# FFN token selection moved to split float32r matmuls, with the split operands sharing SBUF with the expert block-diagonal buffer

A Trainium2 kernel in raw Bass, reviewed for correctness before it was run.

## The reference

~~~python
import numpy as np
import jax
import jax.numpy as jnp
def _softmax(x, axis=-1):
    return jax.nn.softmax(x, axis=axis)
def _gelu(x):
    return jax.nn.gelu(x, approximate=True)
def _silu(x):
    return jax.nn.silu(x)
def _sigmoid(x):
    return jax.nn.sigmoid(x)
def _layernorm(x, axis=-1, eps=1e-05):
    m = jnp.mean(x, axis=axis, keepdims=True)
    v = jnp.var(x, axis=axis, keepdims=True)
    return (x - m) / jnp.sqrt(v + eps)
def _scatter_add(tgt, idx, src, axis=0):
    return tgt.at[idx].add(src)
def _segment_sum(src, seg, n):
    return jax.ops.segment_sum(src, seg, n)
kernel_name = 'mk_adj_ffn_d1_adj_r2_1f863c'
def setup_inputs(seed: int=0):
    np.random.seed(seed)
    _w = jnp.asarray
    def _rec_inputs():
        import jax
        import jax.numpy as jnp
        _gk = jax.random.key(seed)
        x = -0.0002928 + 1 * jax.random.normal(jax.random.fold_in(_gk, 1), (32, 256, 256), jnp.float32)
        _a = jax.random.bernoulli(jax.random.fold_in(_gk, 2), 0.0625, (256, 256))
        adj = _a.astype(jnp.int32)
        return (x, adj)
    x, adj = _rec_inputs()
    def _L0_gnn_setup():
        import jax, jax.numpy as jnp
        import numpy as np
        D_MODEL = 256
        NUM_HEADS = 8
        D_HEAD = D_MODEL // NUM_HEADS
        B, N = (4, 1024)
        key = jax.random.key(seed)
        ks = jax.random.split(key, 10)
        s = 1.0 / np.sqrt(D_MODEL)
        inp = {'h': jax.random.normal(ks[0], (B, N, D_MODEL), dtype=jnp.float32), 'adj': jax.random.randint(ks[1], (N, N), 0, 2, dtype=jnp.int32), 'Wq': jax.random.uniform(ks[2], (D_MODEL, D_MODEL), jnp.float32, -s, s), 'bq': jax.random.uniform(ks[3], (D_MODEL,), jnp.float32, -s, s), 'Wk': jax.random.uniform(ks[4], (D_MODEL, D_MODEL), jnp.float32, -s, s), 'bk': jax.random.uniform(ks[5], (D_MODEL,), jnp.float32, -s, s), 'Wv': jax.random.uniform(ks[6], (D_MODEL, D_MODEL), jnp.float32, -s, s), 'bv': jax.random.uniform(ks[7], (D_MODEL,), jnp.float32, -s, s), 'Wo': jax.random.uniform(ks[8], (D_MODEL, D_MODEL), jnp.float32, -s, s), 'bo': jax.random.uniform(ks[9], (D_MODEL,), jnp.float32, -s, s)}
        return inp
    _L0_gnn_all = _L0_gnn_setup()
    _L0_gnn_in = {k: v for k, v in _L0_gnn_all.items() if k in ('Wq', 'bq', 'Wk', 'bk', 'Wv', 'bv', 'Wo', 'bo')}
    del _L0_gnn_all
    def _L0_ffn_setup():
        import jax, jax.numpy as jnp
        import numpy as np
        NEXPERTS = 16
        key = jax.random.key(seed)
        k1, k2, k3, k4 = jax.random.split(key, 4)
        B, S, D = (4, 1024, 256)
        E, Sets, F = (16, 4, 32)
        scale = 0.02
        return {'x': jax.random.normal(k1, (B, S, D), dtype=jnp.float32), 'controller': jax.random.normal(k2, (D, E, Sets), dtype=jnp.float32) * scale, 'f1': jax.random.normal(k3, (D, E, Sets, F), dtype=jnp.float32) * scale, 'f2': jax.random.normal(k4, (E, Sets, F, D), dtype=jnp.float32) * scale}
    _L0_ffn_all = _L0_ffn_setup()
    _L0_ffn_in = {k: v for k, v in _L0_ffn_all.items() if k in ('controller', 'f1', 'f2')}
    del _L0_ffn_all
    return {'x': x, 'adj': adj, 'L0_gnn_Wq': _L0_gnn_in['Wq'], 'L0_gnn_bq': _L0_gnn_in['bq'], 'L0_gnn_Wk': _L0_gnn_in['Wk'], 'L0_gnn_bk': _L0_gnn_in['bk'], 'L0_gnn_Wv': _L0_gnn_in['Wv'], 'L0_gnn_bv': _L0_gnn_in['bv'], 'L0_gnn_Wo': _L0_gnn_in['Wo'], 'L0_gnn_bo': _L0_gnn_in['bo'], 'L0_ffn_controller': _L0_ffn_in['controller'], 'L0_ffn_f1': _L0_ffn_in['f1'], 'L0_ffn_f2': _L0_ffn_in['f2']}
def reference(x, adj, L0_gnn_Wq, L0_gnn_bq, L0_gnn_Wk, L0_gnn_bk, L0_gnn_Wv, L0_gnn_bv, L0_gnn_Wo, L0_gnn_bo, L0_ffn_controller, L0_ffn_f1, L0_ffn_f2):
    import jax
    import jax.numpy as jnp
    def _L0_gnn_ref(h, adj, Wq, bq, Wk, bk, Wv, bv, Wo, bo):
        import jax, jax.numpy as jnp
        import numpy as np
        D_MODEL = 256
        NUM_HEADS = 8
        D_HEAD = D_MODEL // NUM_HEADS
        B, N = (4, 1024)
        b, n, _ = h.shape
        def split_heads(x):
            return x.reshape(b, n, NUM_HEADS, D_HEAD).transpose(0, 2, 1, 3)
        q = split_heads(h @ Wq.T + bq)
        k = split_heads(h @ Wk.T + bk)
        v = split_heads(h @ Wv.T + bv)
        scale = 1.0 / np.sqrt(D_HEAD)
        scores = jnp.einsum('bhqd,bhkd->bhqk', q, k) * scale
        mask = (adj == 0)[None, None, :, :]
        scores = jnp.where(mask, -jnp.inf, scores)
        attn = jax.nn.softmax(scores, axis=-1)
        out = jnp.einsum('bhqk,bhkd->bhqd', attn, v)
        out = out.transpose(0, 2, 1, 3).reshape(b, n, D_MODEL)
        return out @ Wo.T + bo
    def _L0_ffn_ref(x, controller, f1, f2):
        import jax, jax.numpy as jnp
        import numpy as np
        NEXPERTS = 16
        B, S, D = x.shape
        t = NEXPERTS
        grouped = x.reshape(B, S // t, t, D)
        cont_logits = jnp.einsum('bgtd,des->bgtes', grouped, controller)
        tie = jnp.linspace(0.0, 1e-06, t, dtype=x.dtype).reshape(t, 1, 1)
        cont_logits = cont_logits + tie
        cont_perm = (cont_logits == jnp.max(cont_logits, axis=-3, keepdims=True)).astype(x.dtype)
        intermediate = jnp.einsum('bgtd,desf->bgtesf', grouped, f1)
        inner = jnp.einsum('bgtesf,bgtes->bgesf', intermediate, cont_perm)
        inner = jax.nn.relu(inner)
        inter2 = jnp.einsum('bgesf,esfd->bgesd', inner, f2)
        result = jnp.einsum('bgesd,bgtes->bgtd', inter2, cont_perm)
        return result.reshape(B, S, D)
    x = x + _L0_gnn_ref(_layernorm(x, axis=-1), adj, L0_gnn_Wq, L0_gnn_bq, L0_gnn_Wk, L0_gnn_bk, L0_gnn_Wv, L0_gnn_bv, L0_gnn_Wo, L0_gnn_bo)
    x = x + _L0_ffn_ref(_layernorm(x, axis=-1), L0_ffn_controller, L0_ffn_f1, L0_ffn_f2)
    return x
_drawn_inputs = setup_inputs
def setup_inputs(seed=0):
    import zlib
    import numpy as np
    out = dict(_drawn_inputs(seed))
    spreads = {}
    factors = {'L0_gnn_bq': 28.886, 'L0_gnn_bk': 64.0, 'L0_gnn_bv': 2.804}
    for name, (base, spread) in spreads.items():
        noise = np.random.default_rng([zlib.crc32(name.encode()), seed]).standard_normal(out[name].shape)
        drawn = base * np.exp(spread * noise) if base else spread * noise
        out[name] = jnp.asarray(drawn.astype(out[name].dtype))
    for name, factor in factors.items():
        out[name] = (out[name] * factor).astype(out[name].dtype)
    return out
~~~

## The kernel before

This version passed the check below.

Parts that the change does not touch are left out, as marked.

~~~python
from contextlib import ExitStack
import numpy as np
import concourse.bass as bass
from concourse import mybir
F32 = mybir.dt.float32
F32R = mybir.dt.float32r
BF16 = mybir.dt.bfloat16
I32 = mybir.dt.int32
ALU = mybir.AluOpType
ACT = mybir.ActivationFunctionType
AX = mybir.AxisListType
P = 128
HEADS = 8
EPS = 1e-5
MASKED = -3.0e38
T = 16
def gnn_moe_kernel(nc, x, adj, Wq, bq, Wk, bk, Wv, bv, Wo, bo, controller, f1, f2, out):
    B, N, D = x.shape
    DH = D // HEADS
    KT = D // P
    QT = N // P
    G = HEADS * DH // P
    HPG = P // DH
    PAIRS = HEADS // 2
    SCALE = float(1.0 / np.sqrt(DH))
    TILES = B * N // P
    ES = controller.shape[1] * controller.shape[2]
    F = f1.shape[3]
    CT = 16
    CHUNKS = TILES // CT
    UT = 4
    UNITS = CT // UT
    GPT = P // T
    CG = CT * GPT
    CP = CG // 2
    QUADS = ES // 4
    assert D == 2 * P and N == 2 * P and DH == 32 and ES == 64 and F == 32 and CG == P and B % 4 == 0
    scratch = nc.dram_tensor("scratch", (CHUNKS * CG, ES * D), F32, kind="Internal").ap()
# ... lines 39 to 47 left out
    with ExitStack() as ctx:
        def sb(name, shape, dt=F32):
            return ctx.enter_context(nc.sbuf_tensor(name, shape, dt))
        def sem(name):
            return ctx.enter_context(nc.semaphore(name))
# ... lines 53 to 73 left out
        floor = (nc.sbuf_base + 31) // 32 * 32
        at = [floor]
        def place(name, shape, dt=F32):
            v = nc.alloc_sbuf_tensor_at(name, shape, dt, offset=at[0])
            at[0] += int(np.prod(shape[1:])) * (2 if dt == BF16 else 4)
            return v
        parts = place("parts", [P, 4, G, N], F32R)
        stack = place("stack", [P, 2, HPG, 2, G * N], F32R)
        PTs = place("PTs", [P, HEADS, QT * N])
        Ps = place("Ps", [P, 2, QT, 2, N])
        WT = place("WT", [P, 4, KT, D])
        Vs = place("Vs", [P, 2, QT, D])
        hT = place("hT", [P, KT, N])
        rexp = place("rexp", [P, QT, D])
        rbc = place("rbc", [P, G, N])
        hn = place("hn", [P, QT, D])
        OT = place("OT", [P, G, N])
        bob = place("bob", [P, 2, D])
        maskb = place("maskb", [P, QT, 2, N], BF16)
        attention_end = at[0]
        bvx = Ps[:, 0, 0, :, 0:P]
        wtmp = PTs[:, 0:4, :].rearrange("p h (a d) -> p (h a) d", a=2)
        adjs = PTs[:, 4, :].bitcast(I32).rearrange("p (t k) -> p t k", t=QT)
        adjf = PTs[:, 5, :].rearrange("p (t k) -> p t k", t=QT)
        at[0] = floor
        XS = place("XS", [P, KT, ES, CG])
        h2 = place("h2", [P, 2, UT, D])
        h2T = place("h2T", [P, KT, UT * P])
        LT = h2T[:, 0, :]
        permT = place("permT", [P, CT * P])
        stage = place("stage", [P, 2, 4, D])
        XRlast = nc.alloc_sbuf_tensor_at("XRlast", [P, CT, 4, D], F32, offset=floor)
        XR = stage
        assert at[0] >= attention_end
        one = place("one", [P, 2, UT * P])
        permBD = place("permBD", [P, 2, 2, 4, P])
        innerBD = place("innerBD", [P, 2, 4, 4, 32])
        assert at[0] <= nc.sbuf_usable_end
        bank = [ctx.enter_context(nc.psum_tensor(f"bank{i}", [P, 512], F32)) for i in range(8)]
        S = bank[0:3]
        PTb = bank[4:6]
        Ob = bank[6]
        M = (bank[7], bank[3])
        w_in = sem("w_in")
        ffn_in = sem("ffn_in")
        x_in = [sem("x_in0"), sem("x_in1")]
        consts = sem("consts")
        zeroed = sem("zeroed")
        setup_dve = sem("setup_dve")
        wt_ready = sem("wt_ready")
        wt_saved = sem("wt_saved")
        dve_chain = sem("dve_chain")
        act_chain = sem("act_chain")
        ln_done = sem("ln_done")
# ... lines 128 to 138 left out
        max_done = sem("max_done")
        exp_done = sem("exp_done")
        pt_ready = sem("pt_ready")
        pt_dve = sem("pt_dve")
        pt_act = sem("pt_act")
        pv_ready = sem("pv_ready")
        rexp_done = sem("rexp_done")
        rbc_ready, rbc_saved = sem("rbc_ready"), sem("rbc_saved")
        onorm_done = sem("onorm_done")
        wo_ready = sem("wo_ready")
        res_done = sem("res_done")
        h2_done = sem("h2_done")
        h2T_ready, h2T_saved = sem("h2T_ready"), sem("h2T_saved")
        log_ready, perm_done = sem("log_ready"), sem("perm_done")
        pbt_ready = sem("pbt_ready")
        pbd_dve, pbd_act = sem("pbd_dve"), sem("pbd_act")
        sel_ready = sem("sel_ready")
        sel_dve, sel_act = sem("sel_dve"), sem("sel_act")
        kept = sem("kept")
        in_ready = sem("in_ready")
        in_dve, in_act = sem("in_dve"), sem("in_act")
        f2_ready = sem("f2_ready")
        st_dve, st_act = sem("st_dve"), sem("st_act")
        moved = [sem("moved0"), sem("moved1")]
        gathered = [sem("gathered0"), sem("gathered1")]
        sc_ready = sem("sc_ready")
        fin_done = sem("fin_done")
        out_done = sem("out_done")
        block = ctx.enter_context(nc.Block())
        def in_loop(n):
            return not isinstance(n, int)
        def batches(eng, body):
            body(0, 0, False)
            body(1, 1, False)
            with eng.Fori(1, B // 2 - 1) as i:
                for par in range(2):
                    body(i * 2 + par, par, False)
            body(B - 2, 0, False)
            body(B - 1, 1, True)
        def xbatch(v, b):
            return v[:, b * QT:b * QT + QT, :] if isinstance(b, int) else v[:, bass.ds(b * QT, QT), :]
        def xtile(i):
            return X1[:, i, :] if isinstance(i, int) else X1[:, bass.ds(i, 1), :].rearrange("p o d -> p (o d)")
        def prev(b):
            return b - 1
        def copy_selected(copy, u, m):
            t, k = divmod(m, 2)
            tile = u * UT + t
            src = bank[4 + (8 * u + m) % 3][:, :].rearrange("p (g e) -> p g e", e=ES)
            return copy(XS[:, k, :, GPT * tile:GPT * tile + GPT].rearrange("p e g -> p g e"), src)
        def one_hot_block(half, j):
            r = slice(32 * j, 32 * j + 32)
            return (permBD[r, half, :, j, :],
                    bank[3][r, half * 2 * P:(half + 1) * 2 * P].rearrange("p (t e) -> p t e", t=2))
        def out_bank(s):
            return bank[(7, 0, 1, 2)[s % 4]]
        def inner_block(q, j):
            r = slice(32 * j, 32 * j + 32)
            return innerBD[r, q % 2, :, j, :], bank[q % 2][r, 0:CG].rearrange("p (g i) -> p g i", g=4)
        @block.sync
        def _(sp):
# ... lines 200 to 225 left out
            sp.dma_start(f1s[:, :, :, :], f1.rearrange("(t p) e s f -> p t (e s) f", p=P)).then_inc(ffn_in, 16)
            for half in range(2):
                sp.dma_start(ctl[:, :, half, :], controller.rearrange("(t p) e s -> p t (e s)", p=P)).then_inc(ffn_in, 16)
            sp.dma_start(f2s[:, :, :], f2.rearrange("e s f d -> (e s f) d").rearrange("(q p) d -> p q d", p=P))\
              .then_inc(ffn_in, 16)
# ... lines 231 to 260 left out
            for m in moved:
                sp.wait_ge(m, CHUNKS * (QUADS // 2) * 64)
            for i in range(4):
                rows = slice((CHUNKS - 1) * CG + 4 * GPT * i, (CHUNKS - 1) * CG + 4 * GPT * (i + 1))
                sp.dma_start(XRlast[:, 4 * i:4 * i + 4, :, :].rearrange("p t j d -> p (t j) d"),
                             scratch[rows, :].rearrange("(c two) (e d) -> (two e) c d", two=2, d=D))\
                    .then_inc(last_in[i], 16)
            for s in range(CT // 2):
                store(CHUNKS - 1, s)
            sp.wait_ge(out_done, CHUNKS * (CT // 2) * 16)
        @block.gpsimd
        def _(pool):
            nc.gpsimd.memset(ident[:, :], 0.0).then_inc(consts, 1)
            nc.gpsimd.memset(identb[:, :], 0.0).then_inc(consts, 1)
            pool.wait_ge(consts, 2)
            for m in (ident, identb):
                nc.gpsimd.affine_select(out=m[:, :], in_=m[:, :], compare_op=ALU.not_equal, fill=1.0, base=0,
                                        pattern=[[-1, P]], channel_multiplier=1).then_inc(consts, 1)
            nc.gpsimd.memset(permBD[:, :, :, :, :], 0.0).then_inc(zeroed, 1)
            nc.gpsimd.memset(innerBD[:, :, :, :, :], 0.0).then_inc(zeroed, 1)
            nc.gpsimd.memset(one[:, :, :], 0.0).then_inc(zeroed, 1)
            values = np.linspace(0.0, 1e-6, T).astype(np.float32)
            for t in range(T):
                nc.gpsimd.memset(tie[:, 0, t:t + 1], float(values[t])).then_inc(zeroed, 1)
            pool.wait_ge(bias_done, 1)
            def add_bo(b, par, last):
                pool.wait_ge(ln_done, b + 1)
                xb = xbatch(X1, b)
                nc.gpsimd.tensor_tensor(xb, xb, bob[:, :, :], ALU.add).then_inc(bo_added, 1)
            batches(pool, add_bo)
            def keep(c, u):
                n = c * UNITS + u
                pool.wait_ge(perm_done, n + 1)
                if in_loop(c) or (c - 1) * (CT // 2) + 2 * u + 2 > 0:
                    pool.wait_ge(sc_ready, (c - 1) * (CT // 2) + 2 * u + 2)
                nc.gpsimd.tensor_tensor(permT[:, u * UT * P:(u + 1) * UT * P], one[:, u % 2, :], one[:, u % 2, :],
                                        ALU.mult).then_inc(kept, 1)
            for u in range(UNITS):
                keep(0, u)
            with pool.Fori(1, CHUNKS) as c:
                for u in range(UNITS):
                    keep(c, u)
        @block.tensor
        def _(pe):
            pe.wait_ge(consts, 4)
            pe.wait_ge(w_in, 16 * 9)
            for k in range(4):
                for ob in range(KT):
                    for ib in range(KT):
                        last = nc.tensor.transpose(bank[k][:, ib * D + ob * P:ib * D + ob * P + P],
                                                   wtmp[:, 2 * k + ob, ib * P:ib * P + P], ident[:, :])
                last.then_inc(wt_ready, 1)
            pe.wait_ge(wt_saved, 4)
            pe.wait_ge(setup_dve, 2)
            for k in range(KT):
                last = nc.tensor.matmul(bank[4][:, 0:D], bvx[:, k, :], WT[:, 3, k, :], start=(k == 0), stop=(k == KT - 1))
            last.then_inc(bias_ready, 1)
            pe.wait_ge(bias_done, 1)
            def h_transpose(b):
                pe.wait_ge(ln_done, b + 1)
                if in_loop(b) or b > 0:
                    pe.wait_ge(v_saved, b)
                for t in range(QT):
                    for k in range(KT):
                        last = nc.tensor.transpose(M[0][:, k * N + t * P:k * N + t * P + P],
                                                   hn[:, t, k * P:k * P + P], ident[:, :])
                last.then_inc(hT_ready, 1)
            def project(w, m, ready):
                for g in range(G):
                    for k in range(KT):
                        last = nc.tensor.matmul(m[:, g * N:g * N + N], WT[:, w, k, g * P:g * P + P], hT[:, k, :],
                                                start=(k == 0), stop=(k == KT - 1))
                last.then_inc(ready, 1)
# ... lines 334 to 345 left out
            def v_project(b):
                pe.wait_ge(k_saved, b + 1)
                for t in range(QT):
                    for k in range(KT):
                        last = nc.tensor.matmul(M[0][:, t * D:t * D + D], hT[:, k, t * P:t * P + P], WT[:, 2, k, :],
                                                start=(k == 0), stop=(k == KT - 1))
                last.then_inc(v_ready, 1)
            def scores(b, par, pr):
                if pr < 2:
                    pe.wait_ge(stacked[par][pr], 128 * (b // 2 + 1) if isinstance(b, int) else (b - par) * 64 + 128)
                for t in range(QT):
# ... lines 357 to 360 left out
                    s = S[n % 3]
                    nc.tensor.matmul(s[:, :], identb[:, :], maskb[:, t, :, :], start=True, stop=False)
                    for h in range(2):
                        g, j = divmod(2 * pr + h, HPG)
                        last = nc.tensor.matmul(s[:, h * N:h * N + N], stack[:, par, j, 0, g * N + t * P:g * N + t * P + P],
                                                stack[:, par, j, 1, g * N:g * N + N], start=False, stop=(h == 1))
                    last.then_inc(s_ready, 1)
            def p_transpose(b, par, pr):
                pe.wait_ge(exp_done, b * 8 + 2 * pr + 2)
                for h, copied in ((2 * pr, pt_dve), (2 * pr + 1, pt_act)):
                    if in_loop(b) or b * 4 + pr > 0:
                        pe.wait_ge(copied, b * 4 + pr)
                    for k in range(QT):
                        for t in range(QT):
                            last = nc.tensor.transpose(PTb[h % 2][:, k * N + t * P:k * N + t * P + P],
                                                       Ps[:, pr % 2, t, h % 2, k * P:k * P + P], ident[:, :])
                    last.then_inc(pt_ready, 1)
            def pv(b, par, g):
# ... lines 379 to 384 left out
                for k in range(QT):
                    for j in range(HPG):
                        h = g * HPG + j
                        last = nc.tensor.matmul(Ob[32 * j:32 * j + 32, g * N:g * N + N],
                                                Vs[:, par, k, h * DH:h * DH + DH], PTs[:, h, k * N:k * N + N],
                                                start=(k == 0), stop=(k == QT - 1))
                last.then_inc(pv_ready, 1)
            def r_transpose(b, last):
# ... lines 393 to 398 left out
                for g in range(G):
                    for t in range(QT):
                        last = nc.tensor.transpose(M[1][:, g * N + t * P:g * N + t * P + P],
                                                   rexp[:, t, g * P:g * P + P], ident[:, :])
                last.then_inc(rbc_ready, 1)
            def o_project(b):
                pe.wait_ge(onorm_done, b + 1)
                pe.wait_ge(rbc_saved, b + 1)
                for t in range(QT):
                    for g in range(G):
                        last = nc.tensor.matmul(M[1][:, t * D:t * D + D], OT[:, g, t * P:t * P + P], WT[:, 3, g, :],
                                                start=(g == 0), stop=(g == G - 1))
                last.then_inc(wo_ready, 1)
# ... lines 412 to 429 left out
                p_transpose(b, par, 0)
                if not last:
                    v_project(b + 1)
                scores(b, par, 2)
                p_transpose(b, par, 1)
                if not first:
                    o_project(prev(b))
                scores(b, par, 3)
                p_transpose(b, par, 2)
                if not late:
                    h_transpose(b + 2)
                pv(b, par, 0)
                p_transpose(b, par, 3)
            batches(pe, batch)
            pv(B - 1, 1, 1)
            r_transpose(B - 1, True)
            o_project(B - 1)
            pe.wait_ge(ffn_in, 16 * 4)
            pe.wait_ge(zeroed, 3 + T)
            pe.wait_ge(res_done, B)
            def unit_transpose(n, par):
                pe.wait_ge(h2_done, n + 1)
                for k in range(KT):
                    for t in range(UT):
                        last = nc.tensor.transpose(bank[k][:, t * P:t * P + P],
                                                   h2[:, par, t, k * P:k * P + P], ident[:, :])
                last.then_inc(h2T_ready, 1)
            def logits(n):
                pe.wait_ge(h2T_saved, n + 1)
                if in_loop(n) or n > 0:
                    pe.wait_ge(perm_done, n)
                for k in range(KT):
                    last = nc.tensor.matmul(bank[2][:, :], ctl[:, k, :, :], h2T[:, k, :],
                                            start=(k == 0), stop=(k == KT - 1))
                last.then_inc(log_ready, 1)
            def one_hot_transpose(n, par):
                pe.wait_ge(perm_done, n + 1)
                if in_loop(n) or 2 * n > 0:
                    pe.wait_ge(pbd_dve, 2 * n)
                if in_loop(n) or 2 * n > 0:
                    pe.wait_ge(pbd_act, 2 * n)
                for t in range(UT):
                    last = nc.tensor.transpose(bank[3][:, t * P:t * P + P],
                                               one[:, par, t * P:t * P + P], ident[:, :])
                last.then_inc(pbt_ready, 1)
            def select(c, u, t):
                n = c * UNITS + u
                half = t // 2
                pe.wait_ge(pbd_dve, 2 * n + half + 1)
                pe.wait_ge(pbd_act, 2 * n + half + 1)
                for k in range(KT):
                    m = 8 * u + 2 * t + k
                    if m >= 3:
                        o = m - 3
                        pe.wait_ge(sel_act if o % 2 else sel_dve, c * 4 * UNITS + o // 2 + 1)
                    elif m == 0:
                        if in_loop(c) or c * QUADS > 0:
                            pe.wait_ge(st_dve, c * QUADS)
                        if in_loop(c) or c * QUADS > 0:
                            pe.wait_ge(st_act, c * QUADS)
                    nc.tensor.matmul(bank[4 + m % 3][:, :], h2[:, u % 2, t, k * P:k * P + P],
                                     permBD[:, half, t % 2, :, :], start=True, stop=True).then_inc(sel_ready, 1)
            def expand(c, q):
                n = c * QUADS + q
                if q > 1:
                    if in_loop(n) or n - 1 > 0:
                        pe.wait_ge(in_dve, n - 1)
                    if in_loop(n) or n - 1 > 0:
                        pe.wait_ge(in_act, n - 1)
                for k in range(KT):
                    for j in range(4):
                        last = nc.tensor.matmul(bank[q % 2][32 * j:32 * j + 32, 0:CG],
                                                f1s[:, k, 4 * q + j, :], XS[:, k, 4 * q + j, :],
                                                start=(k == 0), stop=(k == KT - 1))
                last.then_inc(in_ready, 1)
            def contract(c, q):
                n = c * QUADS + q
                pe.wait_ge(in_dve, n + 1)
                pe.wait_ge(in_act, n + 1)
                for hf in range(2):
# ... lines 510 to 512 left out
                    for g in (2 * hf, 2 * hf + 1):
                        last = nc.tensor.matmul(bank[4 + 2 * (q % 2) + hf][:, g % 2 * D:g % 2 * D + D],
                                                innerBD[:, q % 2, g, :, :], f2s[:, q, :], start=True, stop=True)
                    last.then_inc(f2_ready, 1)
            def scatter_last(s):
                if s % 2 == 0:
                    pe.wait_ge(last_in[s // 2], 16)
                if s == 0:
                    pe.wait_ge(kept, CHUNKS * UNITS)
                if s > 3:
                    pe.wait_ge(fin_done, (CHUNKS - 1) * (CT // 2) + s - 3)
                for tt in range(2):
                    for j in range(4):
                        pr = (2 * s + tt) * 4 + j
                        last = nc.tensor.matmul(out_bank(s)[32 * j:32 * j + 32, tt * D:tt * D + D],
                                                permT[:, pr * 32:pr * 32 + 32], XRlast[:, 2 * s + tt, j, :],
                                                start=True, stop=True)
                last.then_inc(sc_ready, 1)
            def scatter(c, s):
                n = c * (CT // 2) + s
                if s == 0:
                    pe.wait_ge(kept, (c + 1) * UNITS)
                if s > 0:
                    pe.wait_ge(fin_done, n)
                for tt in range(2):
                    pe.wait_ge(gathered[tt], (n + 1) * 16)
                    for j in range(4):
                        pr = (2 * s + tt) * 4 + j
                        last = nc.tensor.matmul(bank[7][32 * j:32 * j + 32, tt * D:tt * D + D],
                                                permT[:, pr * 32:pr * 32 + 32], XR[:, tt, j, :],
                                                start=True, stop=True)
                last.then_inc(sc_ready, 1)
            def unit(c, u, front, back):
                n = c * UNITS + u + 1
                select(c, u, 0)
                if front:
# ... lines 549 to 560 left out
            def experts(c):
                pe.wait_ge(sel_dve, (c + 1) * UNITS * 4)
                pe.wait_ge(sel_act, (c + 1) * UNITS * 4)
                expand(c, 0)
                for q in range(QUADS):
# ... lines 566 to 584 left out
        def _(act):
            for t, b in ((bqs, bq), (bks, bk), (bvs, bv)):
                act.dma_start(t[:, :], b.rearrange("(g p) -> p g", p=P), allow_slow_non_contiguous=True).then_inc(w_in, 16)
            act.dma_start(bob[:, :, :], bo.partition_broadcast(P).unsqueeze(1).broadcast_to([P, 2, D])).then_inc(w_in, 16)
            act.wait_ge(w_in, 16 * 9)
            nc.scalar.mul(bqs[:, :], bqs[:, :], SCALE).then_inc(act_chain, 1)
            for k in range(4):
                act.wait_ge(wt_ready, k + 1)
                nc.scalar.mul(WT[:, k, :, :], bank[k][:, :], SCALE if k == 0 else 1.0).then_inc(wt_saved, 1)
            act.wait_ge(act_chain, 1)
            def save_hT(b):
                act.wait_ge(hT_ready, b + 1)
                nc.scalar.copy(hT[:, :, :], M[0][:, :]).then_inc(hT_saved, 1)
            def apply_norm(b):
                act.wait_ge(root_done, b + 1)
# ... lines 600 to 605 left out
            def save_v(b, par):
                act.wait_ge(v_ready, b + 1)
                nc.scalar.copy(Vs[:, par, :, :], M[0][:, :].rearrange("p (t d) -> p t d", t=QT)).then_inc(v_saved, 1)
            def save_high(b, par, which, ready, bias, done):
                act.wait_ge(ready, b + 1)
# ... lines 611 to 641 left out
            def save_pt(b, h):
                act.wait_ge(pt_ready, b * 8 + h + 1)
                if in_loop(b) or 2 * b + h // 4 - 1 > 0:
                    act.wait_ge(pv_ready, 2 * b + h // 4 - 1)
                nc.scalar.copy(PTs[:, h, :], PTb[h % 2][:, :]).then_inc(pt_act, 1)
            def save_rbc(b):
                act.wait_ge(rbc_ready, b + 1)
                nc.scalar.copy(rbc[:, :, :], M[1][:, :]).then_inc(rbc_saved, 1)
            apply_norm(0)
            save_hT(0)
# ... lines 652 to 681 left out
            save_rbc(B - 1)
            def save_h2T(n):
                act.wait_ge(h2T_ready, n + 1)
                if in_loop(n) or n > 0:
                    act.wait_ge(perm_done, n)
                for k in range(KT):
                    last = nc.scalar.copy(h2T[:, k, :], bank[k][:, :])
                last.then_inc(h2T_saved, 1)
            def save_one_hot(n, half):
                act.wait_ge(pbt_ready, n + 1)
                if in_loop(n) or n * 8 - 4 + 4 * half > 0:
                    act.wait_ge(sel_ready, n * 8 - 4 + 4 * half)
                for j in (0, 1):
                    last = nc.scalar.copy(*one_hot_block(half, j))
                last.then_inc(pbd_act, 1)
            def save_selected(c, u, m):
                act.wait_ge(sel_ready, (c * UNITS + u) * 8 + m + 1)
                copy_selected(nc.scalar.copy, u, m).then_inc(sel_act, 1)
            def unit(c, u, front):
                n = c * UNITS + u + 1
                save_selected(c, u, 1)
                if front:
                    save_h2T(n)
                save_selected(c, u, 3)
                save_selected(c, u, 5)
                if front:
                    save_one_hot(n, 0)
                save_selected(c, u, 7)
                if front:
                    save_one_hot(n, 1)
            def experts(c):
                def save_inner(q):
                    act.wait_ge(in_ready, c * QUADS + q + 1)
                    if in_loop(c) or (c * QUADS + q) * 2 - 2 > 0:
                        act.wait_ge(f2_ready, (c * QUADS + q) * 2 - 2)
                    for j in (0, 1):
                        dst, src = inner_block(q, j)
                        last = nc.scalar.activation(dst, src, ACT.Relu)
                    last.then_inc(in_act, 1)
                save_inner(0)
                for q in range(QUADS):
                    if q + 1 < QUADS:
                        save_inner(q + 1)
                    act.wait_ge(f2_ready, (c * QUADS + q) * 2 + 2)
                    if in_loop(c) or (c * (QUADS // 2) + q // 2) * 64 > 0:
                        act.wait_ge(moved[q % 2], (c * (QUADS // 2) + q // 2) * 64)
                    nc.scalar.copy(stage[:, q % 2, 2:4, :], bank[5 + 2 * (q % 2)][:, :]).then_inc(st_act, 1)
            act.wait_ge(zeroed, 3 + T)
            save_h2T(0)
            save_one_hot(0, 0)
            save_one_hot(0, 1)
            for u in range(UNITS):
                unit(0, u, True)
            experts(0)
            with act.Fori(1, CHUNKS - 1) as c:
                for u in range(UNITS):
                    unit(c, u, True)
                experts(c)
            for u in range(UNITS):
                unit(CHUNKS - 1, u, u + 1 < UNITS)
            experts(CHUNKS - 1)
        @block.vector
        def _(dve):
            chain = [0, 0]
            def link(ins):
                chain[1] += 1
# ... lines 748 to 759 left out
            nc.vector.tensor_tensor(bob[:, :, :], bob[:, :, :],
                                    bank[4][:, 0:D].unsqueeze(1).broadcast_to([P, 2, D]), ALU.add).then_inc(bias_done, 1)
            def mark(ins):
                chain[1] += 1
# ... lines 764 to 766 left out
            def root_step(i, n, variance):
                X, Y, A, C = (root[:, j, 0:n] for j in range(4))
# ... lines 769 to 778 left out
            ROOT_STEPS = 11
# ... lines 780 to 804 left out
            def save_low(b, which, g):
# ... lines 806 to 810 left out
                if g == G - 1:
                    low.then_inc((q_saved, k_saved)[which], 1)
            def maximum(b, pr, t):
                n = 2 * pr + t
# ... lines 815 to 817 left out
                nc.vector.tensor_reduce(nmax[:, pr % 2, t, :], S[n % 3][:, :].rearrange("p (h k) -> p h k", h=2),
                                        AX.X, ALU.max, negate=True).then_inc(max_done, 1)
            def save_pt(b, h):
                dve.wait_ge(pt_ready, b * 8 + h + 1)
# ... lines 822 to 864 left out
            FRONT = 2 + ROOT_STEPS
            BACK = 3
            MARKS = FRONT + BACK
# ... lines 868 to 936 left out
            def norm_unit(n, par):
                if in_loop(n) or n * 8 - 8 > 0:
                    dve.wait_ge(sel_ready, n * 8 - 8)
                for t in range(UT):
                    tile = n * UT + t
                    if isinstance(n, int):
                        mean, r = mv2[:, tile, 0:1], root[:, 1, tile:tile + 1]
                    else:
                        mean = mv2[:, bass.ds(tile, 1), 0:1].rearrange("p a b -> p (a b)")
                        r = root[:, 1, bass.ds(tile, 1)]
                    last = nc.vector.tensor_scalar(h2[:, par, t, :], xtile(tile), mean, r, ALU.subtract, ALU.mult)
                last.then_inc(h2_done, 1)
            def one_hot(n, par):
                dve.wait_ge(log_ready, n + 1)
                link(nc.vector.tensor_tensor(LT.rearrange("p (g t) -> p g t", t=T),
                                             bank[2][:, :].rearrange("p (g t) -> p g t", t=T),
                                             tie[:, :, :].broadcast_to([P, UT * GPT, T]), ALU.add))
                link(nc.vector.tensor_reduce(gmax[:, :], LT.rearrange("p (g t) -> p g t", t=T), AX.X, ALU.max))
                if in_loop(n) or n - 1 > 0:
                    dve.wait_ge(kept, n - 1)
                for half in range(2):
                    r = slice(64 * half, 64 * half + 64)
                    def own(v):
                        return v.rearrange("p (c two t) -> p c two t", two=2, t=T)[:, :, half, :]
                    top = gmax[r, :].rearrange("p (c two) -> p c two", two=2)[:, :, half:half + 1]
                    last = nc.vector.tensor_tensor(own(one[r, par, :]), own(LT[r, :]),
                                                   top.broadcast_to([64, UT * 4, T]), ALU.is_equal)
                last.then_inc(perm_done, 1)
            def save_one_hot(n, half):
                dve.wait_ge(pbt_ready, n + 1)
                if in_loop(n) or n * 8 - 4 + 4 * half > 0:
                    dve.wait_ge(sel_ready, n * 8 - 4 + 4 * half)
                for j in (2, 3):
                    last = nc.vector.tensor_copy(*one_hot_block(half, j))
                last.then_inc(pbd_dve, 1)
            def save_selected(c, u, m):
                dve.wait_ge(sel_ready, (c * UNITS + u) * 8 + m + 1)
                copy_selected(nc.vector.tensor_copy, u, m).then_inc(sel_dve, 1)
            def in_last(c):
                return isinstance(c, int) and c == CHUNKS - 1
            def finish(c, s):
                n = c * (CT // 2) + s
                dve.wait_ge(sc_ready, n + 1)
                xb = X1[:, 2 * n:2 * n + 2, :] if isinstance(n, int) else X1[:, bass.ds(n * 2, 2), :]
                product = out_bank(s) if in_last(c) else bank[7]
                nc.vector.tensor_tensor(xb, xb, product[:, :].rearrange("p (t d) -> p t d", t=2), ALU.add)\
                    .then_inc(fin_done, 1)
            def unit(c, u, front, back):
                n = c * UNITS + u + 1
                chain[0], chain[1] = (n - 1) * 2 + base + 2, 0
                if front:
                    norm_unit(n, (u + 1) % 2)
                save_selected(c, u, 0)
                save_selected(c, u, 2)
                if front:
                    one_hot(n, (u + 1) % 2)
                save_selected(c, u, 4)
                if back:
                    finish(c - 1, 2 * u)
                if front:
                    save_one_hot(n, 0)
                save_selected(c, u, 6)
                if back:
                    finish(c - 1, 2 * u + 1)
                if front:
                    save_one_hot(n, 1)
            def experts(c):
                def save_inner(q):
                    dve.wait_ge(in_ready, c * QUADS + q + 1)
                    if in_loop(c) or (c * QUADS + q) * 2 - 2 > 0:
                        dve.wait_ge(f2_ready, (c * QUADS + q) * 2 - 2)
                    for j in (2, 3):
                        dst, src = inner_block(q, j)
                        last = nc.vector.tensor_scalar(dst, src, 0.0, None, ALU.max)
                    last.then_inc(in_dve, 1)
                save_inner(0)
                for q in range(QUADS):
                    if q + 1 < QUADS:
                        save_inner(q + 1)
                    dve.wait_ge(f2_ready, (c * QUADS + q) * 2 + 1)
                    if in_loop(c) or (c * (QUADS // 2) + q // 2) * 64 > 0:
                        dve.wait_ge(moved[q % 2], (c * (QUADS // 2) + q // 2) * 64)
                    nc.vector.tensor_copy(stage[:, q % 2, 0:2, :], bank[4 + 2 * (q % 2)][:, :]).then_inc(st_dve, 1)
            dve.wait_ge(zeroed, 3 + T)
            chain[0], chain[1] = base, 0
            norm_unit(0, 0)
            one_hot(0, 0)
            save_one_hot(0, 0)
            save_one_hot(0, 1)
            for u in range(UNITS):
                unit(0, u, True, False)
            experts(0)
            with dve.Fori(1, CHUNKS - 1) as c:
                for u in range(UNITS):
                    unit(c, u, True, True)
                experts(c)
            for u in range(UNITS):
                unit(CHUNKS - 1, u, u + 1 < UNITS, True)
            experts(CHUNKS - 1)
            for s in range(CT // 2):
                finish(CHUNKS - 1, s)
    return nc
_INS = ['x', 'adj', 'L0_gnn_Wq', 'L0_gnn_bq', 'L0_gnn_Wk', 'L0_gnn_bk', 'L0_gnn_Wv', 'L0_gnn_bv', 'L0_gnn_Wo',
        'L0_gnn_bo', 'L0_ffn_controller', 'L0_ffn_f1', 'L0_ffn_f2']
def kernel(**inputs):
# ... lines 1042 to 1045 left out
    for name in _INS:
        a = np.ascontiguousarray(inputs[name])
        arrays[f"in_{name}"] = a
        args.append(nc.dram_tensor(f"in_{name}", a.shape, mybir.dt.from_np(a.dtype), kind="ExternalInput").ap())
    shape = inputs['x'].shape
    args.append(nc.dram_tensor("out_0", shape, F32, kind="ExternalOutput").ap())
# ... lines 1052 to 1055 left out
~~~

## The change

The change makes the one-hot selection matmuls faster without losing fp32 accuracy. Each normalised tile `h2` is split into a float32r high part, rounded by ScalarE, and a float32r remainder, computed by GpSimd. Both are multiplied by the 0/1 matrix `permBD` and accumulated in one PSUM group. To save space, `split` occupies the bytes of `innerBD`, so VectorE clears `innerBD` again once per chunk, between selection and the expert phase.

~~~diff
--- before.py
+++ after.py
@@ -105,9 +105,10 @@
         XRlast = nc.alloc_sbuf_tensor_at("XRlast", [P, CT, 4, D], F32, offset=floor)
         XR = stage
         assert at[0] >= attention_end
         one = place("one", [P, 2, UT * P])
-        permBD = place("permBD", [P, 2, 2, 4, P])
+        permBD = place("permBD", [P, 2, 2, 4, P], F32R)
+        split = nc.alloc_sbuf_tensor_at("split", [P, 2, 2, D], F32R, offset=at[0])
         innerBD = place("innerBD", [P, 2, 4, 4, 32])
         assert at[0] <= nc.sbuf_usable_end
         bank = [ctx.enter_context(nc.psum_tensor(f"bank{i}", [P, 512], F32)) for i in range(8)]
         S = bank[0:3]
@@ -153,8 +154,10 @@
         pbt_ready = sem("pbt_ready")
         pbd_dve, pbd_act = sem("pbd_dve"), sem("pbd_act")
         sel_ready = sem("sel_ready")
         sel_dve, sel_act = sem("sel_dve"), sem("sel_act")
+        high_done, low_done = sem("high_done"), sem("low_done")
+        cleared = sem("cleared")
         kept = sem("kept")
         in_ready = sem("in_ready")
         in_dve, in_act = sem("in_dve"), sem("in_act")
         f2_ready = sem("f2_ready")
@@ -275,10 +278,9 @@
             pool.wait_ge(consts, 2)
             for m in (ident, identb):
                 nc.gpsimd.affine_select(out=m[:, :], in_=m[:, :], compare_op=ALU.not_equal, fill=1.0, base=0,
                                         pattern=[[-1, P]], channel_multiplier=1).then_inc(consts, 1)
-            nc.gpsimd.memset(permBD[:, :, :, :, :], 0.0).then_inc(zeroed, 1)
-            nc.gpsimd.memset(innerBD[:, :, :, :, :], 0.0).then_inc(zeroed, 1)
+            nc.gpsimd.memset(permBD[:, :, :, :, :].bitcast(F32), 0.0).then_inc(zeroed, 1)
             nc.gpsimd.memset(one[:, :, :], 0.0).then_inc(zeroed, 1)
             values = np.linspace(0.0, 1e-6, T).astype(np.float32)
             for t in range(T):
                 nc.gpsimd.memset(tie[:, 0, t:t + 1], float(values[t])).then_inc(zeroed, 1)
@@ -294,13 +296,26 @@
                 if in_loop(c) or (c - 1) * (CT // 2) + 2 * u + 2 > 0:
                     pool.wait_ge(sc_ready, (c - 1) * (CT // 2) + 2 * u + 2)
                 nc.gpsimd.tensor_tensor(permT[:, u * UT * P:(u + 1) * UT * P], one[:, u % 2, :], one[:, u % 2, :],
                                         ALU.mult).then_inc(kept, 1)
-            for u in range(UNITS):
-                keep(0, u)
+            def low(n, par, t):
+                pool.wait_ge(high_done, n * 4 + t + 1)
+                nc.gpsimd.tensor_tensor(split[:, t % 2, 1, :], h2[:, par, t, :], split[:, t % 2, 0, :].bitcast(F32),
+                                        ALU.subtract).then_inc(low_done, 1)
+            def chunk(c):
+                low(c * UNITS, 0, 0)
+                low(c * UNITS, 0, 1)
+                for u in range(UNITS):
+                    n = c * UNITS + u
+                    low(n, u % 2, 2)
+                    low(n, u % 2, 3)
+                    if u + 1 < UNITS:
+                        low(n + 1, (u + 1) % 2, 0)
+                        low(n + 1, (u + 1) % 2, 1)
+                    keep(c, u)
+            chunk(0)
             with pool.Fori(1, CHUNKS) as c:
-                for u in range(UNITS):
-                    keep(c, u)
+                chunk(c)
         @block.tensor
         def _(pe):
             pe.wait_ge(consts, 4)
             pe.wait_ge(w_in, 16 * 9)
@@ -444,9 +459,9 @@
             pv(B - 1, 1, 1)
             r_transpose(B - 1, True)
             o_project(B - 1)
             pe.wait_ge(ffn_in, 16 * 4)
-            pe.wait_ge(zeroed, 3 + T)
+            pe.wait_ge(zeroed, 2 + T)
             pe.wait_ge(res_done, B)
             def unit_transpose(n, par):
                 pe.wait_ge(h2_done, n + 1)
                 for k in range(KT):
@@ -474,8 +489,9 @@
                 last.then_inc(pbt_ready, 1)
             def select(c, u, t):
                 n = c * UNITS + u
                 half = t // 2
+                pe.wait_ge(low_done, n * 4 + t + 1)
                 pe.wait_ge(pbd_dve, 2 * n + half + 1)
                 pe.wait_ge(pbd_act, 2 * n + half + 1)
                 for k in range(KT):
                     m = 8 * u + 2 * t + k
@@ -486,10 +502,12 @@
                         if in_loop(c) or c * QUADS > 0:
                             pe.wait_ge(st_dve, c * QUADS)
                         if in_loop(c) or c * QUADS > 0:
                             pe.wait_ge(st_act, c * QUADS)
-                    nc.tensor.matmul(bank[4 + m % 3][:, :], h2[:, u % 2, t, k * P:k * P + P],
-                                     permBD[:, half, t % 2, :, :], start=True, stop=True).then_inc(sel_ready, 1)
+                    for i in range(2):
+                        last = nc.tensor.matmul(bank[4 + m % 3][:, :], split[:, t % 2, i, k * P:k * P + P],
+                                                permBD[:, half, t % 2, :, :], start=(i == 0), stop=(i == 1))
+                    last.then_inc(sel_ready, 1)
             def expand(c, q):
                 n = c * QUADS + q
                 if q > 1:
                     if in_loop(n) or n - 1 > 0:
@@ -696,23 +714,39 @@
                 last.then_inc(pbd_act, 1)
             def save_selected(c, u, m):
                 act.wait_ge(sel_ready, (c * UNITS + u) * 8 + m + 1)
                 copy_selected(nc.scalar.copy, u, m).then_inc(sel_act, 1)
+            def high(n, par, t):
+                act.wait_ge(h2_done, n + 1)
+                if in_loop(n) or n * 8 + 2 * t - 2 > 0:
+                    act.wait_ge(sel_ready, n * 8 + 2 * t - 2)
+                nc.scalar.copy(split[:, t % 2, 0, :], h2[:, par, t, :]).then_inc(high_done, 1)
             def unit(c, u, front):
                 n = c * UNITS + u + 1
+                if u == 0:
+                    high(n - 1, 0, 0)
+                    high(n - 1, 0, 1)
                 save_selected(c, u, 1)
+                high(n - 1, u % 2, 2)
                 if front:
                     save_h2T(n)
                 save_selected(c, u, 3)
+                high(n - 1, u % 2, 3)
                 save_selected(c, u, 5)
                 if front:
                     save_one_hot(n, 0)
+                if u + 1 < UNITS:
+                    high(n, (u + 1) % 2, 0)
                 save_selected(c, u, 7)
+                if u + 1 < UNITS:
+                    high(n, (u + 1) % 2, 1)
                 if front:
                     save_one_hot(n, 1)
             def experts(c):
                 def save_inner(q):
                     act.wait_ge(in_ready, c * QUADS + q + 1)
+                    if q < 2:
+                        act.wait_ge(cleared, c * 2 + q + 1)
                     if in_loop(c) or (c * QUADS + q) * 2 - 2 > 0:
                         act.wait_ge(f2_ready, (c * QUADS + q) * 2 - 2)
                     for j in (0, 1):
                         dst, src = inner_block(q, j)
@@ -725,9 +759,9 @@
                     act.wait_ge(f2_ready, (c * QUADS + q) * 2 + 2)
                     if in_loop(c) or (c * (QUADS // 2) + q // 2) * 64 > 0:
                         act.wait_ge(moved[q % 2], (c * (QUADS // 2) + q // 2) * 64)
                     nc.scalar.copy(stage[:, q % 2, 2:4, :], bank[5 + 2 * (q % 2)][:, :]).then_inc(st_act, 1)
-            act.wait_ge(zeroed, 3 + T)
+            act.wait_ge(zeroed, 2 + T)
             save_h2T(0)
             save_one_hot(0, 0)
             save_one_hot(0, 1)
             for u in range(UNITS):
@@ -995,8 +1029,13 @@
                     finish(c - 1, 2 * u)
                 if front:
                     save_one_hot(n, 0)
                 save_selected(c, u, 6)
+                if u == UNITS - 1:
+                    for i in range(2):
+                        if in_loop(c) or (c * UNITS + u) * 8 + 6 + 2 * i > 0:
+                            dve.wait_ge(sel_ready, (c * UNITS + u) * 8 + 6 + 2 * i)
+                        nc.vector.memset(innerBD[:, i, :, :, :], 0.0).then_inc(cleared, 1)
                 if back:
                     finish(c - 1, 2 * u + 1)
                 if front:
                     save_one_hot(n, 1)
@@ -1016,9 +1055,9 @@
                     dve.wait_ge(f2_ready, (c * QUADS + q) * 2 + 1)
                     if in_loop(c) or (c * (QUADS // 2) + q // 2) * 64 > 0:
                         dve.wait_ge(moved[q % 2], (c * (QUADS // 2) + q // 2) * 64)
                     nc.vector.tensor_copy(stage[:, q % 2, 0:2, :], bank[4 + 2 * (q % 2)][:, :]).then_inc(st_dve, 1)
-            dve.wait_ge(zeroed, 3 + T)
+            dve.wait_ge(zeroed, 2 + T)
             chain[0], chain[1] = base, 0
             norm_unit(0, 0)
             one_hot(0, 0)
             save_one_hot(0, 0)
~~~

## The check

The check is the build for the chip, then a run in the instruction-level simulator with its race detector on. The run must end, and the outputs must be finite and agree with the reference within bounds. The ways it can end:

A. it passes
B. a data race: two accesses to the same memory (SBUF, PSUM or DRAM) that nothing orders, a PSUM bank conflict among them
C. a semaphore race: a wait that different increments can meet, or an increment or clear that is not ordered with a wait and can change what the wait sees
D. deadlock or hang: instructions wait on each other for ever, whether the build finds the cycle, the simulator stops, or the run times out
E. NaN or inf turns up in an output or on the way
F. wrong values: finite, but they differ from the reference by more than the check allows
G. a read of memory that was never written or still holds another tile's data, or an access out of bounds
H. the build refuses the kernel: no space, an operand or instruction that the hardware rules do not allow, or a check of the builder such as low-precision accumulation
I. the chip stops the program with an error

## The review, before the run

**Overlay.** `split` is `[P, 2, 2, D]`, 1024 words per partition. `innerBD` is `[P, 2, 4, 4, 32]`, also 1024 words at the same offset. The halves match: `split[:, i]` is `innerBD[:, i]`, 512 words each.

**split, write after read.** `select` increments `sel_ready` once per `k`, after the `i == 1` matmul, so still 8 per unit. `high(n, par, t)` waits for `n * 8 + 2 * t - 2`.
- For t=2 the slot's last reader is t=0 of the same unit, which ends at 8n+2. The wait is 8n+2.
- For t=0 the last reader is t=2 of unit n-1, which ends at 8n-2. The wait is 8n-2.
- t=1 and t=3 work out the same way.

GpSimd's `low` waits only for `high_done`, but ScalarE had already passed the `sel_ready` wait, so its write is ordered too. PE waits `low_done, n * 4 + t + 1`, and `low` follows `high`, so both halves are ready.

**split against innerBD, expert phase to next chunk.** `high(n - 1, 0, 0)` runs after ScalarE's `experts(c-1)`, whose last `f2_ready` wait is 2·QUADS·c. That covers every contract matmul, and through `in_dve` VectorE's block writes as well.

**split to innerBD within a chunk.** The clears wait for `sel_ready` at N·8+6 and N·8+8, the ends of t=2 and t=3 of the last unit. `if u + 1 < UNITS` keeps `high` from refilling `split` before the clear. ScalarE waits `cleared, c * 2 + q + 1` for q=0 and q=1, against two increments per chunk. PE reads the zeros after `in_dve`, which a later VectorE instruction raises.

**Least trusted place.** VectorE's own `save_inner(0)` writes blocks of `innerBD` after its memset with no wait on `cleared`. `in_ready` depends on `sel_dve` from before the memset, so only program order on one engine separates the two writes. This is write after write in one in-order queue. Other VectorE instructions sit between them: `finish`, `save_one_hot`, or both. The Trainium skill's "VectorE: DVE Perf Modes" reports stale same-engine reads, not reordered writes. The kernel already takes a later completion on an engine as covering earlier ones (`last.then_inc(...)`). A detector that demands a semaphore even here would report a race.

**h2.** ScalarE and GpSimd are new readers. `norm_unit(n)` waits `sel_ready` 8n-8, so every select through unit n-2 is done, and those selects waited for `low`. RAW goes through `h2_done`, then `high_done`.

**Deadlock.** GpSimd now runs `low(n+1, 0..1)` before `keep(c, u)`.
- `one_hot(N+1)` needs `kept` ≥ N, hence `keep` of unit N-1, hence `high(N, 1)`. ScalarE does that in unit N-1 after `sel_ready` 8N, so nothing points forward.
- At a chunk's end `keep(c, 3)` needs only `low(N, 2..3)` and `scatter(c-1, 7)`.
- `select` of the last tile needs `high(N, 3)`, issued after `save_selected` 3, which needs only select 1.
- The clear at N·8+8 needs m=31, whose bank wait is on VectorE's local m=4, already past.

The PE order inside `unit` is partly left out.

**Counts.** One memset left `zeroed`, and all three visible waits became `2 + T`. `high_done` and `low_done` rise 4 per unit, matching their waits; CHUNKS is 4, so values stay small.

**Uninitialised reads.** `innerBD` is cleared in chunk 0 before use, `split` is fully written per tile, and `permBD` is still zeroed through the F32 view.

**Dtypes.** Both select operands are float32r, as in the attention scores. Input reads go through `bitcast(F32)`. New are a GpSimd float32r output and an F32 memset under a float32r operand. A builder rule against either would refuse the kernel; none is visible, and zero is exact in both formats.

**Numerics.** Products with 0/1 are exact, and high plus low keeps nearly all of fp32. Logits still use unsplit `h2`, so the argmax cannot move.

**PSUM.** Bank reuse `4 + m % 3` keeps its waits; the group starts at `i == 0` and covers the full bank.

Chances: A 0.66, B 0.14, C 0.01, D 0.04, E 0.01, F 0.03, G 0.01, H 0.09, I 0.01.

Forecast: A

## The result

The version failed with a data race.

~~~text
RaceCondition: Single-core race (core 0)
WRITE(innerBD_71) without proper synchronization with prior op WRITE(innerBD_71) which is DVE instruction #1567, but this WRITE is only synchronized with DVE instructions through #1566.
Prior Instruction I-6486 : DVE Memset wait:S[sel_ready]>=30 out=[dt.float32@innerBD_71_set:[[1024, 128], [1, 512]]] mode=Const constant=0  update:S[cleared]++1
Current Instruction I-6494 : DVE TensorScalarPtr wait:S[in_ready]>=1 out=[dt.float32@innerBD_71_set+65600:[[1024, 32], [128, 4], [1, 32]]] in=[dt.float32@bank0_set+32768:[[512, 32], [1, 128]], 0] op0=AluOpType.max reverse0=False op1=AluOpType.bypass reverse1=False apply_transpose=False is_tensor_scalar_addr=False is_scalar_tensor_tensor=False is_tensor_tensor_scan=False negate_second_output=False 
~~~

## The repair

A later version passed the same check. Against the failing version:

~~~diff
--- before.py
+++ after.py
@@ -1036,18 +1036,20 @@
                             dve.wait_ge(sel_ready, (c * UNITS + u) * 8 + 6 + 2 * i)
                         nc.vector.memset(innerBD[:, i, :, :, :], 0.0).then_inc(cleared, 1)
                 if back:
                     finish(c - 1, 2 * u + 1)
                 if front:
                     save_one_hot(n, 1)
             def experts(c):
                 def save_inner(q):
                     dve.wait_ge(in_ready, c * QUADS + q + 1)
+                    if q < 2:
+                        dve.wait_ge(cleared, c * 2 + q + 1)
                     if in_loop(c) or (c * QUADS + q) * 2 - 2 > 0:
                         dve.wait_ge(f2_ready, (c * QUADS + q) * 2 - 2)
                     for j in (2, 3):
                         dst, src = inner_block(q, j)
                         last = nc.vector.tensor_scalar(dst, src, 0.0, None, ALU.max)
                     last.then_inc(in_dve, 1)
                 save_inner(0)
                 for q in range(QUADS):
                     if q + 1 < QUADS:
~~~

## Why

**The fault.** Before the change, GpSimd zeroed `innerBD` once, and VectorE had waited on `zeroed` before touching it. The change moves the clearing to VectorE, once per chunk, in `unit`:

`nc.vector.memset(innerBD[:, i, :, :, :], 0.0).then_inc(cleared, 1)`

VectorE then writes the same bytes in `save_inner`: `last = nc.vector.tensor_scalar(dst, src, 0.0, None, ALU.max)`. ScalarE's `save_inner` received `act.wait_ge(cleared, c * 2 + q + 1)`. VectorE's `save_inner` received nothing.

**Reading the message.**
- The prior write waits for `sel_ready` >= 30. With c=0, u=3, i=0, `(c * UNITS + u) * 8 + 6 + 2 * i` is 24 + 6 = 30, so it is the first clear of chunk 0, over half 0.
- The current write waits for `in_ready` >= 1, so c=0, q=0. Its offset 65600 is 64 * 1024 + 64: partition 64, word 64, the j=2 block of half 0. It lies wholly inside the cleared half.

**Why VectorE is known only through #1566.** The one wait that `save_inner(0)` makes in chunk 0 is on `in_ready`. `expand(0, 0)` raises it, and `experts` on PE first waits `sel_dve, (c + 1) * UNITS * 4` = 16. The sixteenth `sel_dve` increment comes from `save_selected(0, 3, 6)`, the VectorE instruction directly in front of the first memset. So completion comes back to VectorE for that copy, matching #1566, and the memset is the next instruction, #1567.

The `f2_ready` wait does not help. For c=0 it is skipped at q=0 and q=1, where its value is -2 and 0. In later chunks the value at q=0 and q=1 belongs to the previous chunk. No VectorE instruction at or after the memset has its completion carried back to VectorE by a wait before the write. The detector did not accept program order on one engine as ordering these two writes.

**The repair.** Its two added lines are the whole cure:

`if q < 2:`
`dve.wait_ge(cleared, c * 2 + q + 1)`

For q=0 VectorE waits until the clear of half 0 has completed; for q=1, until that of half 1. The q=1 wait is needed as well: in the code shown, `in_ready` for q=1 rests on no wait that covers the second memset. From q=2 on, the `f2_ready` wait covers the contraction two quads back. That contraction waited for `in_act`, which ScalarE raises only after its own `cleared` wait.

The wait adds no deadlock, because both increments come from instructions earlier in VectorE's own stream. It is a real ordering of start after completion, not a way round the checker. Every other line of the repair's diff is context.

**Not settled.** The message reports only the first pair. That the q=1 pair and later chunks would also have been reported is what the code shown suggests (part of `experts` on PE is left out), but it was not run. The message gives no values, so it does not show that any output differed. The repaired version passed the same check, so the split arithmetic, the float32r operands and the shared bytes needed no further change.

## On a chip

Probably only the checker objects. By the hold model on the Trainium skill's page "VectorE: DVE Perf Modes", a Vector instruction whose output starts in another quadrant than the last SBUF output starts only when all earlier ones have finished; the block write starts in quadrant 2, after an output that started in quadrant 0 or 3, so it would be held behind the memset. The page calls this a model and measures no write after write, so harm on silicon is unlikely but not excluded by anything shown.

## The review in hindsight

The review found the exact pair, `save_inner(0)` after the memset "with no wait on `cleared`", and showed that `in_ready` reaches back only to `sel_dve` from before the memset. It called this the least trusted place, gave B 0.14, and still forecast A.

A true remark was applied where it does not fit: "The kernel already takes a later completion on an engine as covering earlier ones (`last.then_inc(...)`)." That is true, and the tool's "through #1566" counts the same way. But it concerns a completion that a wait carries back to the engine making the later access. Here no VectorE completion at or after the memset is carried back to VectorE by a wait before the write, so the rule covers nothing.

The forecast then leaned on "one in-order queue" ordering the two writes, although the review said that a detector might demand a semaphore even here. Visible code argued against leaning on it. The kernel pays for same-engine order elsewhere: `pool.wait_ge(consts, 2)` between a GpSimd memset and GpSimd's `affine_select` on the same tiles, and, as far as its partly omitted body lets one tell, `link(...)` on the VectorE steps through `LT`; in both, the later instruction also reads what the earlier one wrote. Other VectorE rewrites come back through another engine: `innerBD` through `f2_ready`, `permBD` through `sel_ready`, `one` through `kept`. The new memset followed by `save_inner` was the pair without such a path. The asymmetry was also in the diff: ScalarE's `save_inner` gained a `cleared` wait and its VectorE twin did not.

## What to carry to other kernels

When an initialising write moves onto an engine that also writes the buffer later, check that this engine itself waits for the write's completion, not only the other engines. Program order on one queue did not satisfy the race detector for a write after a write; trace which completions the later instruction's waits carry back and see whether the earlier write is among them. When a change adds a wait to one of two mirrored routines, ask why the other has none.
